# A change to a kernel

A Trainium2 kernel in raw Bass. Each change is traced through the code before it is run; then its result is given, and at the end why.

## The inputs

From the reference program:

~~~python
kernel_name = 'mk_conv_preact_d2_conv_nchw256_75f7cd'
~~~

The reference program's inputs, by name, type and shape:

~~~text
x: float32 [4, 256, 64, 64]
L0_conv_Wq: float32 [32, 256]
L0_conv_bq: float32 [32]
L0_conv_Wk: float32 [32, 256]
L0_conv_bk: float32 [32]
L0_conv_Wv: float32 [256, 256]
L0_conv_bv: float32 [256]
L0_conv_gamma: float32 [1]
L1_conv_w1: float32 [32, 256]
L1_conv_b1: float32 [32]
L1_conv_g1: float32 [32]
L1_conv_be1: float32 [32]
L1_conv_m1: float32 [32]
L1_conv_v1: float32 [32]
L1_conv_w2: float32 [256, 528]
L1_conv_b2: float32 [256]
L1_conv_g2: float32 [256]
L1_conv_be2: float32 [256]
L1_conv_m2: float32 [256]
L1_conv_v2: float32 [256]
~~~

## The kernel

This version passes the check below. Parts that the changes do not touch are left out, as marked.

~~~python
from contextlib import ExitStack
import concourse.bass as bass
from concourse import mybir
B, C, HW = 4, 256, 4096
CK = C // 8
MID = 32
PAIRS = MID * (MID + 1) // 2
P = 128
CH = 512
NCH = HW // CH
NT = HW // P
QT = CH // P
H2 = C // P
GROUP = 8
REM = PAIRS - 4 * P
W2C = 4 * P + 96
GN_EPS = 1e-5
BN_EPS = 1e-5
GN_MAX = 182.0
TINY = 1e-30
F16_TOP = 2.0 ** 15
QK_TOP = 2.0 ** 14
M_ROWS = (2.0 ** 14, 2.0 ** 3, 2.0 ** -8)
LO = 2.0 ** 11
EXP_SHIFT = 8.0
SLOTS = 4
LEAD = 5
V_BQ, V_BK, V_BV, V_GAMMA, V_B1, V_G1, V_BE1, V_M1, V_V1 = 0, 1, 2, 4, 5, 6, 7, 8, 9
V_B2, V_G2, V_BE2, V_M2, V_V2, V_FROW, V_N = 10, 12, 14, 16, 18, 20, 21
def build(nc, x, wq, wk, wv, w1, w2, vec, ident, gmean, sel, out):
    f32, f16 = mybir.dt.float32, mybir.dt.float16
    ACT = mybir.ActivationFunctionType
    ALU = mybir.AluOpType
    AX = mybir.AxisListType.X
    ds = bass.ds
    ctx = ExitStack()
    with ctx:
        def sb(name, shape, dt):
            return ctx.enter_context(nc.sbuf_tensor(name, shape, dt))
        def sem(name):
            return ctx.enter_context(nc.semaphore(name))
# ... lines 42 to 49 left out
        p32 = sb("p32", [P, SLOTS, CH], f32)
        ph = sb("ph", [P, SLOTS, CH], f16)
        pl = sb("pl", [P, SLOTS, CH], f16)
        mx = sb("mx", [P, NT, NCH], f32)
        nm = sb("nm", [P, QT], f32)
        mw = sb("mw", [P, 6], f32)
        r1 = sb("r1", [P, 2 * QT], f32)
        r2 = sb("r2", [P, QT], f32)
        mrow = sb("mrow", [P, QT, P], f16)
        rinv = sb("rinv", [P, QT], f32)
        ot = sb("ot", [P, QT, C], f32)
        bst = sb("bst", [P, H2, NCH, 6], f32)
# ... lines 62 to 82 left out
        idh = sb("idh", [P, P], f16)
        gm = sb("gm", [P, P], f32)
        ones = sb("ones", [P, P], f32)
# ... lines 86 to 95 left out
        bq = sb("bq", [96, 1], f32)
        bk = sb("bk", [96, 1], f32)
        esc = sb("esc", [P, 1], f32)
        eshift = sb("eshift", [P, 1], f32)
        vout = sb("vout", [P, H2], f32)
        gbv = sb("gbv", [P, H2], f32)
        s1a = sb("s1a", [P, 1], f32)
# ... lines 103 to 105 left out
        acc = [ctx.enter_context(nc.psum_tensor(f"acc{i}", [P, CH], f32)) for i in range(QT)]
        sps = [ctx.enter_context(nc.psum_tensor(f"sps{i}", [P, CH], f32)) for i in range(2)]
        tps = [ctx.enter_context(nc.psum_tensor(f"tps{i}", [P, CH], f32)) for i in range(2)]
# ... lines 109 to 128 left out
        t_free = sem("t_free")
        nm_ok = sem("nm_ok")
        m_pool = sem("m_pool")
        m_rows = sem("m_rows")
        m_mm = sem("m_mm")
        m_ok = sem("m_ok")
        s_mm = sem("s_mm")
        ph_ok, p32_ok, pl_ok = sem("ph_ok"), sem("p32_ok"), sem("pl_ok")
        p_free = sem("p_free")
        acc_mm = sem("acc_mm")
        rinv_ok = sem("rinv_ok")
        ot_ok = sem("ot_ok")
        o_mm = sem("o_mm")
        x1_ok = sem("x1_ok")
        bv_ok = sem("bv_ok")
# ... lines 144 to 148 left out
        og_free = [sem("og_free0"), sem("og_free1")]
        block = ctx.enter_context(nc.Block())
        class Steps:
            def __init__(self, eng, s, base=0):
                self.eng, self.s, self.base, self.n = eng, s, base, 0
            def __call__(self, ins):
                ins.then_inc(self.s, 1)
                self.n += 1
                self.eng.wait_ge(self.s, self.base + self.n)
        NLOADS = 9
        GN_STEPS = 7
        M_STEPS = 6
        xv = x.rearrange("b (h p) n -> b p h n", p=P)
        ov = out.rearrange("b (h p) n -> b p h n", p=P)
        R_BANK = [acc[1], acc[2], acc[3], tps[0], tps[1]]
        Y_BANK = acc[0]
        Z_BANK = sps
        (K_NQ, K_NK, K_PR, K_SUM, K_C2, K_A, K_BB, K_T, K_RS1, K_INV1, K_T1, K_YB, K_A2, K_AA, K_IA) = range(15)
        K_RV, K_RW, K_INV2, K_MX, K_U, K_W = 16, 18, 20, 22, 24, 26
        mark = {}
        def h_bank(c, k):
            return acc[2 * (c % 2) + k]
        @block.sync
        def _(sp):
            for dst, src in ((vs[:], vec), (wqn[:], wq), (wkn[:], wk), (wvn, wv), (w1n[:], w1), (w2n, w2), (idn[:], ident),
                             (gm[:], gmean), (selh[:], sel)):
                sp.dma_start(dst, src).then_inc(w_in, 16)
            for c in range(NCH):
                sp.dma_start(xs[:, :, c * CH:(c + 1) * CH], xv[0, :, :, c * CH:(c + 1) * CH]).then_inc(x_in[c], 16)
            def store(b, c):
                sp.wait_ge(res_ok, b * NCH + c + 1)
                sp.dma_start(ov[ds(b, 1), :, :, c * CH:(c + 1) * CH].rearrange("a p h n -> (a p) h n"),
                             og[:, c % 2]).then_inc(og_free[c % 2], 16)
            with sp.Fori(0, B - 1) as b:
                for c in range(NCH):
                    store(b, c)
                    sp.dma_start(xs[:, :, c * CH:(c + 1) * CH],
                                 xv[ds(b + 1, 1), :, :, c * CH:(c + 1) * CH].rearrange("a p h n -> (a p) h n")
                                 ).then_inc(x_in[c], 16)
            for c in range(NCH):
                store(B - 1, c)
            for par in range(2):
                sp.wait_ge(og_free[par], 16 * (B * NCH // 2 + 1))
        @block.vector
        def _(dve):
            V = nc.vector
            s = Steps(dve, set_dve)
            def col(k, n=1, p=P):
                return sc[0:p, k:k + n]
            def vc(k, n=1, p=P):
                return vs[0:p, k:k + n]
            carried = [0]
            def carry_wait():
                carried[0] = (carried[0] + 1) % 16
                V.memset(spare[:, carried[0]:carried[0] + 1], 0.0)
            def magnitude(o, v, least):
                s(V.scalar_tensor_tensor(o, v, -1.0, v, ALU.mult, ALU.max))
                s(V.tensor_scalar(o, o, least, None, ALU.add))
# ... lines 207 to 274 left out
            s(V.tensor_tensor(t2[:], t2[:], vc(V_BE2, 2), ALU.add))
            s(V.tensor_tensor(col(K_INV2, 2), col(K_INV2, 2), col(K_MX, 2), ALU.mult))
            s(V.tensor_scalar(sc2[:], col(K_INV2, 2), col(K_IA), None, ALU.mult))
            s(V.memset(eshift[:], EXP_SHIFT))
            mark["scaled"] = s.n
            dve.wait_ge(set_act, 1)
            V.tensor_tensor(wqT[:, 1], acc[0][:, 0:192].rearrange("p (h c) -> p h c", h=2), wqT[:, 0], ALU.subtract)
# ... lines 282 to 288 left out
            def moments(n):
                g = Steps(dve, gn_dve, n * GN_STEPS)
                dve.wait_ge(st_ok, n + 1)
                carry_wait()
                for h in range(H2):
                    last = V.bn_aggr(bag[:, h], bst[:, h].rearrange("p c k -> p (c k)"))
                g(last)
                g(V.tensor_tensor(gmq[:], bag[:, :, 0], bag[:, :, 0], ALU.mult))
                g(V.tensor_copy(gin[:, :, 0], bag[:, :, 0]))
                V.tensor_tensor(gin[:, :, 1], bag[:, :, 1], gmq[:], ALU.add).then_inc(gn_in, 1)
                dve.wait_ge(gn_pe, n + 1)
                g(V.tensor_copy(gsb[:].rearrange("p h k -> p (h k)"), sps[0][:, 0:4]))
                g(V.tensor_tensor(gmq[:], gsb[:, :, 0], gsb[:, :, 0], ALU.mult))
                g(V.tensor_tensor(gve[:], gsb[:, :, 1], gmq[:], ALU.subtract))
                g(V.tensor_scalar(gve[:], gve[:], 0.0, GN_EPS, ALU.max, ALU.add))
                V.tensor_copy(nbias[:], gsb[:, :, 0]).then_inc(gn_var, 1)
                dve.wait_ge(gn_pow, n + 1)
                dve.wait_ge(gn_var, n + 1)
                V.scalar_tensor_tensor(nbias[:], gsb[:, :, 0], -1.0, rstd[:], ALU.mult, ALU.mult).then_inc(gn_ok, 1)
                dve.wait_ge(gn_ok, n + 1)
            def normed(n, par, at):
                dve.wait_ge(xl_ok, n + 1)
                for h in range(H2):
                    last = V.tensor_scalar(xn[:, par, h], xs[:, h, at], rstd[:, h:h + 1], nbias[:, h:h + 1],
                                           ALU.mult, ALU.add)
                last.then_inc(xn_ok, 1)
            def project_low(n, c):
                at = slice(c * CH, (c + 1) * CH)
                dve.wait_ge(f_hi, n + 1)
                V.scalar_tensor_tensor(fst[64:96, at], sps[0][64:96, :], bq[64:96], fst[64:96, at],
                                       ALU.add, ALU.subtract).then_inc(f_lo, 1)
                dve.wait_ge(g_hi, n + 1)
                V.scalar_tensor_tensor(gst[32:64, at], sps[1][32:64, :], bk[32:64], gst[32:64, at],
                                       ALU.add, ALU.subtract).then_inc(g_lo, 1)
                for k in range(2):
                    dve.wait_ge(h_hi, 2 * n + k + 1)
                    t = c * QT + 2 * k
                    V.tensor_tensor(htl[:, t:t + 2], h_bank(c, k)[:].rearrange("p (t c) -> p t c", t=2),
                                    hth[:, t:t + 2, 0:C], ALU.subtract).then_inc(h_lo, 1)
            def piece_max(n, tile, c, par):
                dve.wait_ge(t_mm, n + 1)
                V.reduce_max(mx[:, ds(tile, 1), c], tps[par][:], AX).then_inc(t_free, 1)
            def tile_max(n, tile, k):
                dve.wait_ge(t_free, n + 2)
                carry_wait()
                V.tensor_reduce(nm[:, k:k + 1], mx[:, ds(tile, 1)], AX, ALU.max, negate=True).then_inc(nm_ok, 1)
            def finish_block(n, J, half_):
                dve.wait_ge(o_mm, 2 * n + half_ + 1)
                at = ds(J * CH, CH)
                V.scalar_tensor_tensor(xs[:, half_, at], tps[1 - half_][:], vout[:, half_:half_ + 1],
                                       xs[:, half_, at], ALU.mult, ALU.add).then_inc(x1_ok, 1)
            def stats(n, J, half_):
                dve.wait_ge(x1_ok, 2 * n + half_ + 1)
                return V.bn_stats(bst[:, half_, ds(J, 1)].rearrange("p a k -> p (a k)"), xs[:, half_, ds(J * CH, CH)])
            def group(b, J, q, maxima=True, finish=False, last=False):
                k = J * QT + q
                T = b * (NT * NCH) + J * NT + q * 8
                N = b * (NT * NCH) + (k + LEAD) * 8
                for u in range(8):
                    dve.wait_ge(p32_ok, T + u + 1)
                    V.tensor_tensor(pl[:, u % SLOTS], p32[:, u % SLOTS], ph[:, u % SLOTS],
                                    ALU.subtract).then_inc(pl_ok, 1)
                    if finish and u in (1, 2):
                        if u == 1:
                            dve.wait_ge(bv_ok, b + 1)
                        finish_block(b * NCH + J - 1, J - 1, u - 1)
                    if finish and u in (2, 3):
                        stats(b * NCH + J - 1, J - 1, u - 2)
                    if maxima:
                        piece_max(N + u, k + LEAD, u, u % 2)
                if last:
                    for j in range(QT):
                        if j + 1 < QT:
                            dve.wait_ge(acc_mm, (b * NCH + J) * (QT - 1) + j + 1)
                        else:
                            dve.wait_ge(p_free, SLOTS + T + 8)
                        V.reciprocal(rinv[:, j:j + 1], acc[j][:, C:C + 1]).then_inc(rinv_ok, 1)
                if maxima:
                    tile_max(N + 8, k + LEAD, (q + LEAD) % QT)
            def products(n, g, par):
                rows = P if g < 4 else 96
                dve.wait_ge(sel_mm, 5 * n + g + 1)
                dve.wait_ge(y_ok, n + 1)
                V.tensor_tensor(pb[0:rows, g], ybig[0:rows, par], R_BANK[g][0:rows, :],
                                ALU.mult).then_inc(pb_ok, 1)
            def product_low(n, g):
                dve.wait_ge(qh_ok, 5 * n + g + 1)
                if g < 4:
                    V.scalar_tensor_tensor(ql[:, g], qh[:, g], -LO, pb[:, g], ALU.mult,
                                           ALU.add).then_inc(ql_ok, 1)
                else:
                    V.scalar_tensor_tensor(qh[64:96, g], qh[64:96, g], -LO, pb[64:96, g], ALU.mult,
                                           ALU.add).then_inc(ql_ok, 1)
            def y_low(n, par):
                dve.wait_ge(yh_ok, n + 1)
                V.scalar_tensor_tensor(yst[32:64, par], yst[32:64, par], -LO, ybig[32:64, par], ALU.mult,
                                       ALU.add).then_inc(yl_ok, 1)
            with dve.Fori(0, B) as b:
                nb = b * (2 * NCH)
# ... lines 388 to 390 left out
                        last = V.bn_stats(bst[:, h, c], xs[:, h, c * CH:(c + 1) * CH])
                last.then_inc(st_ok, 1)
                moments(b * 2)
                normed(nb, 0, slice(0, CH))
                for c in range(NCH):
                    if c + 1 < NCH:
                        normed(nb + c + 1, (c + 1) % 2, slice((c + 1) * CH, (c + 2) * CH))
                    project_low(b * NCH + c, c)
                    if c:
                        for t in range(LEAD):
                            piece_max(b * (NT * NCH) + (c - 1) * LEAD + t, t, c - 1, ((c - 1) * LEAD + t) % 2)
                for t in range(LEAD):
                    piece_max(b * (NT * NCH) + (NCH - 1) * LEAD + t, t, NCH - 1, ((NCH - 1) * LEAD + t) % 2)
                for t in range(LEAD):
                    if t >= QT:
                        dve.wait_ge(m_rows, b * NT + t - QT + 1)
                    tile_max(b * (NT * NCH) + NCH * LEAD, t, t % QT)
                group(b, 0, 0)
                with dve.Fori(0, NCH - 2) as J:
                    for q in (1, 2):
                        group(b, J, q)
                    group(b, J, 3, last=True)
                    group(b, J + 1, 0, finish=True)
                for q in (1, 2):
                    group(b, NCH - 2, q)
                group(b, NCH - 2, 3, maxima=False, last=True)
                group(b, NCH - 1, 0, maxima=False, finish=True)
                for q in (1, 2):
                    group(b, NCH - 1, q, maxima=False)
                group(b, NCH - 1, 3, maxima=False, last=True)
                for h in range(H2):
                    finish_block(b * NCH + NCH - 1, NCH - 1, h)
                for h in range(H2):
                    last = stats(b * NCH + NCH - 1, NCH - 1, h)
                last.then_inc(st_ok, 1)
                moments(b * 2 + 1)
                for c in range(2):
                    normed(nb + NCH + c, c, slice(c * CH, (c + 1) * CH))
                y_low(b * NCH, 0)
                for c in range(NCH):
                    n = b * NCH + c
# ... lines 432 to 440 left out
                    products(n, 4, c % 2)
                    product_low(n, 3)
                    product_low(n, 4)
                    if c + 2 < NCH:
                        normed(nb + NCH + c + 2, c % 2, slice((c + 2) * CH, (c + 3) * CH))
        @block.gpsimd
        def _(pool):
            nc.gpsimd.memset(exps[:, 0:3], -0.5).then_inc(xl_ok, 2)
            nc.gpsimd.memset(exps[:, 3:4], 0.5).then_inc(t_free, 2)
            nc.gpsimd.memset(mrow[:, 0:1], 0.0).then_inc(p_free, SLOTS)
            nc.gpsimd.memset(mrow[:, 1:2], 0.0).then_inc(ot_ok, QT)
            nc.gpsimd.memset(mrow[:, 2:QT], 0.0).then_inc(m_ok, QT)
            nc.gpsimd.memset(hth[:, :, C:C + 1], 1.0).then_inc(og_free[0], 16)
            nc.gpsimd.memset(ones[:, 0:P // 2], 1.0).then_inc(og_free[1], 16)
            for i in range(3):
                nc.gpsimd.memset(mw[:, i:i + 1], M_ROWS[i])
                nc.gpsimd.memset(mw[:, 3 + i:4 + i], 1 / M_ROWS[i])
            nc.gpsimd.memset(ones[:, P // 2:], 1.0).then_inc(set_pool, 1)
            pool.wait_ge(set_pool, 1)
            pool.wait_ge(set_dve, mark["variances"])
            nc.gpsimd.tensor_tensor(sc[:, K_W:K_W + 3], sc[:, K_W:K_W + 3], exps[:, 0:3],
                                    ALU.pow).then_inc(set_pool, 1)
            pool.wait_ge(set_dve, mark["ratio"])
            nc.gpsimd.tensor_tensor(sc[0:96, K_A:K_A + 1], sc[0:96, K_T:K_T + 1], exps[0:96, 3:4],
                                    ALU.pow).then_inc(set_pool, 1)
            pool.wait_ge(set_dve, mark["square"])
            nc.gpsimd.tensor_tensor(sc[:, K_AA:K_AA + 1], sc[:, K_A2:K_A2 + 1], exps[:, 3:4],
                                    ALU.pow).then_inc(set_pool, 1)
            def power(n):
                pool.wait_ge(gn_var, n)
                nc.gpsimd.tensor_tensor(rstd[:], gve[:], exps[:, 0:2], ALU.pow).then_inc(gn_pow, 1)
            def low(n, c, at):
                pool.wait_ge(xh_ok, n + c + 1)
                pool.wait_ge(xn_ok, n + c + 1)
                for h in range(H2):
                    last = nc.gpsimd.tensor_tensor(xl[:, h, at], xn[:, c % 2, h], xh[:, h, at], ALU.subtract)
                last.then_inc(xl_ok, 1)
            def split_max(n, k):
                pool.wait_ge(nm_ok, n + 1)
                pool.wait_ge(m_ok, n + 1)
                step = Steps(pool, m_pool, n * M_STEPS)
                tt = nc.gpsimd.tensor_tensor
                m, rest_, part = mrow[:, k], nm[:, k:k + 1], r2[:, k:k + 1]
                for i in range(3):
                    new = m[:, 96 + i:97 + i]
                    ins = tt(new, rest_, mw[:, 3 + i:4 + i], ALU.mult)
                    if i == 2:
                        ins.then_inc(m_rows, 1)
                        break
                    step(ins)
                    step(tt(part, new, mw[:, i:i + 1], ALU.mult))
                    left = r1[:, 2 * k + i:2 * k + i + 1]
                    step(tt(left, rest_, part, ALU.subtract))
                    rest_ = left
            def residual(b, c):
                pool.wait_ge(z_ok, 2 * (b * NCH + c + 1))
                pool.wait_ge(og_free[c % 2], 16 * (b * (NCH // 2) + c // 2 + 1))
                for h in range(H2):
                    last = nc.gpsimd.tensor_tensor(og[:, c % 2, h], xs[:, h, c * CH:(c + 1) * CH],
                                                   zt[:, c % 2, h], ALU.add)
                last.then_inc(res_ok, 1)
            with pool.Fori(0, B) as b:
                power(b * 2 + 1)
                for c in range(NCH):
                    low(b * (2 * NCH), c, slice(c * CH, (c + 1) * CH))
                pool.wait_ge(set_pool, 1)
                pool.wait_ge(xh_ok, b * (2 * NCH) + NCH)
                pool.wait_ge(xn_ok, b * (2 * NCH) + NCH)
                for h in range(H2):
                    last = nc.gpsimd.tensor_scalar(xs[:, h], xs[:, h], 1.0, gbv[:, h:h + 1], ALU.mult, ALU.add)
                last.then_inc(bv_ok, 1)
                with pool.Fori(0, NT // QT) as jj:
                    for u in range(QT):
                        split_max(b * NT + jj * QT + u, u)
                power(b * 2 + 2)
                for c in range(2):
                    low(b * (2 * NCH) + NCH, c, slice(c * CH, (c + 1) * CH))
                for c in range(NCH):
                    if c + 2 < NCH:
                        low(b * (2 * NCH) + NCH, c + 2, slice((c + 2) * CH, (c + 3) * CH))
                    residual(b, c)
        @block.scalar
        def _(act):
            A = nc.scalar.activation
            act.wait_ge(set_pool, 1)
            act.wait_ge(set_dve, mark["zeros"])
            act.wait_ge(w_in, 16 * NLOADS)
            A(fst[96:P, :], gst[96:P, :], ACT.Identity, bias=vs[96:P, V_FROW:V_FROW + 1])
            act.wait_ge(set_pe, 3)
            A(wqT[:, 0], acc[0][:, 0:192].rearrange("p (h c) -> p h c", h=2), ACT.Copy)
            A(wkT[:, 0], acc[1][:, 0:192].rearrange("p (h c) -> p h c", h=2), ACT.Copy)
# ... lines 532 to 534 left out
            A(w2T[:, 0, 2:4], sps[1][:].rearrange("p (g c) -> p g c", g=2), ACT.Copy)
            A(w2r[:], tps[0][0:96, 0:C], ACT.Copy).then_inc(set_act, 1)
            act.wait_ge(set_act, 1)
            A(w2T[:, 2], w2T[:, 0], ACT.Copy, scale=1.0 / LO)
            A(w2r[64:96, :], w2r[64:96, :], ACT.Copy, scale=1.0 / LO).then_inc(set_act, 1)
            def high(n, at):
                for h in range(H2):
                    last = A(xh[:, h, at], xs[:, h, at], ACT.Identity, bias=nbias[:, h:h + 1],
                             scale=rstd[:, h:h + 1])
                last.then_inc(xh_ok, 1)
            def project_high(n, c):
                at = slice(c * CH, (c + 1) * CH)
                act.wait_ge(f_mm, n + 1)
                A(fst[0:96, at], sps[0][0:96, :], ACT.Identity, bias=bq[:]).then_inc(f_hi, 1)
                act.wait_ge(g_mm, n + 1)
                A(gst[0:96, at], sps[1][0:96, :], ACT.Identity, bias=bk[:]).then_inc(g_hi, 1)
                for k in range(2):
                    act.wait_ge(h_mm, 2 * n + k + 1)
                    t = c * QT + 2 * k
                    A(hth[:, t:t + 2, 0:C], h_bank(c, k)[:].rearrange("p (t c) -> p t c", t=2),
                      ACT.Copy).then_inc(h_hi, 1)
            def group(b, J, q, rows=True, last=False):
                k = J * QT + q
                T = b * (NT * NCH) + J * NT + q * 8
                for u in range(8):
                    act.wait_ge(s_mm, T + u + 1)
                    act.wait_ge(p_free, T + u + 1)
                    A(ph[:, u % SLOTS], sps[u % 2][:], ACT.Exp, bias=eshift[:], scale=esc[:]).then_inc(ph_ok, 1)
                    A(p32[:, u % SLOTS], sps[u % 2][:], ACT.Exp, bias=eshift[:], scale=esc[:]).then_inc(p32_ok, 1)
                    if rows and u == 4:
                        act.wait_ge(m_mm, b * NT + k + LEAD)
                        A(gst[96:99, ds((k + LEAD - 1) * P, P)], tps[0][96:99, 0:P], ACT.Copy).then_inc(m_ok, 1)
                if last:
                    for j in range(QT):
                        act.wait_ge(rinv_ok, (b * NCH + J) * QT + j + 1)
                        A(ot[:, j], acc[j][:, 0:C], ACT.Copy, scale=rinv[:, j:j + 1]).then_inc(ot_ok, 1)
            def y_high(n, par):
                act.wait_ge(y_mm, n + 1)
                A(ybig[:, par], Y_BANK[:], ACT.Relu, bias=t1a[:], scale=s1a[:]).then_inc(y_ok, 1)
                act.wait_ge(y_ok, n + 1)
                A(yst[:, par], ybig[0:64, par], ACT.Copy, scale=1.0 / LO).then_inc(yh_ok, 1)
            def product_high(n, g):
                rows = P if g < 4 else 96
                act.wait_ge(pb_ok, 5 * n + g + 1)
                A(qh[0:rows, g], pb[0:rows, g], ACT.Copy, scale=1.0 / LO).then_inc(qh_ok, 1)
            with act.Fori(0, B) as b:
                act.wait_ge(gn_ok, 2 * b + 1)
                high(0, slice(0, CH))
                for c in range(NCH):
                    if c + 1 < NCH:
                        high(0, slice((c + 1) * CH, (c + 2) * CH))
                    project_high(b * NCH + c, c)
                act.wait_ge(m_mm, b * NT + QT)
                A(gst[96:99, 0:CH], tps[0][96:99, :], ACT.Copy).then_inc(m_ok, QT)
                group(b, 0, 0)
                with act.Fori(0, NCH - 2) as J:
                    for q in (1, 2):
                        group(b, J, q)
                    group(b, J, 3, last=True)
                    group(b, J + 1, 0)
                for q in (1, 2):
                    group(b, NCH - 2, q)
                group(b, NCH - 2, 3, last=True)
                for q in (0, 1, 2):
                    group(b, NCH - 1, q, rows=False)
                group(b, NCH - 1, 3, rows=False, last=True)
                act.wait_ge(gn_ok, 2 * b + 2)
                for c in range(2):
                    high(0, slice(c * CH, (c + 1) * CH))
                y_high(b * NCH, 0)
                for c in range(NCH):
                    n = b * NCH + c
# ... lines 607 to 611 left out
                    for h in range(H2):
                        act.wait_ge(z_mm, 2 * n + h + 1)
                        if c >= 2:
                            act.wait_ge(res_ok, n - 1)
                        A(zt[:, c % 2, h], Z_BANK[h][:], ACT.Relu, bias=t2[:, h:h + 1],
                          scale=sc2[:, h:h + 1]).then_inc(z_ok, 1)
                    if c + 2 < NCH:
                        high(0, slice((c + 2) * CH, (c + 3) * CH))
        @block.tensor
        def _(pe):
            mm = nc.tensor.matmul
            pe.wait_ge(w_in, 16 * NLOADS)
            pe.wait_ge(set_pool, 1)
            pe.wait_ge(set_dve, mark["bounds"])
            mm(acc[0][:, 0:1], ones[0:CK, :], sc[0:CK, K_PR:K_PR + 1], start=True, stop=True).then_inc(set_pe, 1)
            pe.wait_ge(set_dve, mark["squares"])
            mm(acc[1][:, 0:1], ones[0:MID, :], sc[0:MID, K_YB:K_YB + 1], start=True, stop=True).then_inc(set_pe, 1)
            pe.wait_ge(set_dve, mark["scaled"])
            tr = nc.tensor.transpose
# ... lines 631 to 644 left out
            def three(out, wT, at, cols):
                for i in range(H2):
                    for w, v in ((0, xh), (0, xl), (1, xh)):
                        last = mm(out, wT[:, w, i, cols], v[:, i, at], start=(i == 0 and w == 0 and v is xh),
                                  stop=(i == H2 - 1 and w == 1))
                return last
            def moments(n):
                pe.wait_ge(gn_in, n + 1)
                mm(sps[0][:, 0:4], gm[:], gin[:].rearrange("p h k -> p (h k)"), start=True,
                   stop=True).then_inc(gn_pe, 1)
            def project(b, c):
# ... lines 656 to 664 left out
                for k in range(2):
# ... lines 666 to 673 left out
                    last.then_inc(h_mm, 1)
            def piece(n, tile, c, par):
                pe.wait_ge(t_free, n + 1)
                mm(tps[par][:], gst[0:96, ds(tile * P, P)], fst[0:96, c * CH:(c + 1) * CH], start=True,
                   stop=True).then_inc(t_mm, 1)
            def scores(T, tile, J, par, first=False):
                if not first:
                    pe.wait_ge(p32_ok, T - 1)
                mm(sps[par][:], fst[:, tile * P:(tile + 1) * P], gst[:, ds(J * CH, CH)], start=True,
                   stop=True).then_inc(s_mm, 1)
            def transposed(n, h):
                pe.wait_ge(ot_ok, QT * (n + 2))
                for j in range(QT):
                    last = tr(tps[1 - h][:, j * P:(j + 1) * P], ot[:, j, h * P:(h + 1) * P], idn[:])
                last.then_inc(o_mm, 1)
            def group(b, J, q, maxima=True, rows=True, finish=False, end=False):
                k = J * QT + q
                T = b * (NT * NCH) + J * NT + q * 8
                N = b * (NT * NCH) + (k + LEAD) * 8
                for u in range(8):
                    t = q * 8 + u
                    if t + 2 < NT:
                        scores(T + u + 2, t + 2, J, u % 2)
                    elif not end:
                        if t + 2 == NT:
                            pe.wait_ge(m_ok, b * NT + (J + 2) * QT + QT)
                        scores(T + u + 2, t + 2 - NT, J + 1, u % 2)
                    slot = u % SLOTS
                    pe.wait_ge(ph_ok, T + u + 1)
                    for j in range(QT):
                        if t == 0:
                            pe.wait_ge(ot_ok, (b * NCH + J) * QT + j + 1)
                        w = ph[:, slot, j * P:(j + 1) * P]
                        mm(acc[j][:, 0:C + 1], w, hth[:, t], start=(t == 0), stop=False)
                        mm(acc[j][:, 0:C], w, htl[:, t], start=False, stop=False)
                    pe.wait_ge(pl_ok, T + u + 1)
                    for j in range(QT):
                        last = mm(acc[j][:, 0:C + 1], pl[:, slot, j * P:(j + 1) * P], hth[:, t], start=False,
                                  stop=(t == NT - 1))
                        if t == NT - 1 and j + 1 < QT:
                            last.then_inc(acc_mm, 1)
                    last.then_inc(p_free, 1)
                    if rows and u == 4:
                        tile = k + LEAD - 1
                        if maxima:
                            pe.wait_ge(t_free, N + u + 1)
                        pe.wait_ge(m_rows, b * NT + tile + 1)
                        mm(tps[0][:, 0:P], mrow[:, (q + LEAD - 1) % QT], idh[:], start=True,
                           stop=True).then_inc(m_mm, 1)
                        pe.wait_ge(m_ok, b * NT + tile + 1 + QT)
                    if finish and u in (1, 2):
                        n = b * NCH + J - 1
                        if maxima:
                            pe.wait_ge(t_free, N + u + 1)
                        transposed(n, u - 1)
                        pe.wait_ge(x1_ok, 2 * n + u)
                    if maxima:
                        piece(N + u, k + LEAD, u, u % 2)
            def project_y(b, c):
                n = b * NCH + c
                pe.wait_ge(xl_ok, b * (2 * NCH) + NCH + c + 3)
                if c:
                    pe.wait_ge(y_ok, n)
                three(Y_BANK[:], w1T, slice(c * CH, (c + 1) * CH), slice(0, P)).then_inc(y_mm, 1)
            def select(n, par):
                pe.wait_ge(yl_ok, n + 1)
                for g in range(5):
                    cols = slice(g * P, min((g + 1) * P, W2C))
                    rows = P if g < 4 else 96
                    mm(R_BANK[g][0:rows, :], selh[:, cols], yst[:, par], start=True, stop=True).then_inc(sel_mm, 1)
            with pe.Fori(0, B) as b:
                moments(2 * b)
# ... lines 746 to 808 left out
def kernel(x, L0_conv_Wq, L0_conv_bq, L0_conv_Wk, L0_conv_bk, L0_conv_Wv, L0_conv_bv, L0_conv_gamma,
# ... lines 810 to 816 left out
    def column(i, c):
        lo, hi = sorted((c, (c + i) % MID))
        return base[hi - lo] + lo
# ... lines 820 to 829 left out
        at = 4 * P + r * 32
# ... lines 831 to 835 left out
    for k, v in ((V_BQ, L0_conv_bq), (V_BK, L0_conv_bk)):
        vec[:96, k] = np.tile(np.asarray(v), 3)
    vec[:, V_GAMMA] = np.asarray(L0_conv_gamma)[0]
    for k, v in ((V_B1, L1_conv_b1), (V_G1, L1_conv_g1), (V_BE1, L1_conv_be1), (V_M1, L1_conv_m1),
                 (V_V1, L1_conv_v1)):
        vec[:, k] = np.tile(np.asarray(v), 4)
# ... lines 842 to 845 left out
    arrays = {
        "x": np.ascontiguousarray(np.asarray(x).reshape(B, C, HW)),
        "wq": np.tile(np.asarray(L0_conv_Wq), (3, 1)),
        "wk": np.tile(np.asarray(L0_conv_Wk), (3, 1)),
        "wv": np.ascontiguousarray(np.asarray(L0_conv_Wv).reshape(H2, P, C).transpose(1, 0, 2)),
        "w1": np.tile(np.asarray(L1_conv_w1), (4, 1)),
# ... lines 852 to 858 left out
    args = [nc.dram_tensor(k, a.shape, mybir.dt.from_np(a.dtype), kind="ExternalInput").ap()
            for k, a in arrays.items()]
    args.append(nc.dram_tensor("out", (B, C, HW), mybir.dt.float32, kind="ExternalOutput").ap())
# ... lines 862 to 865 left out
~~~

## The check

Each version is built for the chip and then run in the instruction-level simulator with its race detector on. The run must end, and the outputs must be finite and agree with the reference within bounds. A version can fail by a data race, a semaphore race, a deadlock, NaN or inf, wrong values, a read of memory that it has not written, or a refusal by the build. The simulator fills memory that was never written with NaN and refuses most reads of bytes that still belong to an earlier tile.

## Change 1, to the kernel above

~~~diff
--- before.py
+++ after.py
@@ -52,9 +52,10 @@
         pl = sb("pl", [P, SLOTS, CH], f16)
         mx = sb("mx", [P, NT, NCH], f32)
         nm = sb("nm", [P, QT], f32)
-        mw = sb("mw", [P, 6], f32)
-        r1 = sb("r1", [P, 2 * QT], f32)
+        mw = sb("mw", [P, 7, QT], f32)
+        r1 = sb("r1", [P, 2, QT], f32)
         r2 = sb("r2", [P, QT], f32)
+        r3 = sb("r3", [P, QT], f32)
         mrow = sb("mrow", [P, QT, P], f16)
         rinv = sb("rinv", [P, QT], f32)
         ot = sb("ot", [P, QT, C], f32)
@@ -96,7 +97,6 @@
         bq = sb("bq", [96, 1], f32)
         bk = sb("bk", [96, 1], f32)
         esc = sb("esc", [P, 1], f32)
-        eshift = sb("eshift", [P, 1], f32)
         vout = sb("vout", [P, H2], f32)
         gbv = sb("gbv", [P, H2], f32)
         s1a = sb("s1a", [P, 1], f32)
@@ -137,7 +137,8 @@
         p_free = sem("p_free")
         acc_mm = sem("acc_mm")
         rinv_ok = sem("rinv_ok")
-        ot_ok = sem("ot_ok")
+        ot_act = sem("ot_act")
+        ot_dve = sem("ot_dve")
         o_mm = sem("o_mm")
         x1_ok = sem("x1_ok")
         bv_ok = sem("bv_ok")
@@ -157,7 +158,7 @@
                 self.eng.wait_ge(self.s, self.base + self.n)
         NLOADS = 9
         GN_STEPS = 7
-        M_STEPS = 6
+        M_STEPS = 7
         xv = x.rearrange("b (h p) n -> b p h n", p=P)
         ov = out.rearrange("b (h p) n -> b p h n", p=P)
         R_BANK = [acc[1], acc[2], acc[3], tps[0], tps[1]]
@@ -275,7 +276,8 @@
             s(V.tensor_tensor(t2[:], t2[:], vc(V_BE2, 2), ALU.add))
             s(V.tensor_tensor(col(K_INV2, 2), col(K_INV2, 2), col(K_MX, 2), ALU.mult))
             s(V.tensor_scalar(sc2[:], col(K_INV2, 2), col(K_IA), None, ALU.mult))
-            s(V.memset(eshift[:], EXP_SHIFT))
+            s(V.tensor_scalar(mw[:, 6], mw[:, 0], 0.0, col(K_C2), ALU.mult, ALU.add))
+            s(V.tensor_scalar(mw[:, 6], mw[:, 6], EXP_SHIFT, None, ALU.mult))
             mark["scaled"] = s.n
             dve.wait_ge(set_act, 1)
             V.tensor_tensor(wqT[:, 1], acc[0][:, 0:192].rearrange("p (h c) -> p h c", h=2), wqT[:, 0], ALU.subtract)
@@ -340,7 +342,18 @@
             def stats(n, J, half_):
                 dve.wait_ge(x1_ok, 2 * n + half_ + 1)
                 return V.bn_stats(bst[:, half_, ds(J, 1)].rearrange("p a k -> p (a k)"), xs[:, half_, ds(J * CH, CH)])
-            def group(b, J, q, maxima=True, finish=False, last=False):
+            def divide(b, J):
+                n = b * NCH + J
+                for j in range(QT):
+                    if j + 1 < QT:
+                        dve.wait_ge(acc_mm, n * (QT - 1) + j + 1)
+                    else:
+                        dve.wait_ge(p_free, SLOTS + (n + 1) * NT)
+                    V.reciprocal(rinv[:, j:j + 1], acc[j][:, C:C + 1]).then_inc(rinv_ok, 1)
+                for j in (2, 3):
+                    dve.wait_ge(rinv_ok, n * QT + j + 1)
+                    V.tensor_scalar(ot[:, j], acc[j][:, 0:C], rinv[:, j:j + 1], None, ALU.mult).then_inc(ot_dve, 1)
+            def group(b, J, q, maxima=True, finish=False):
                 k = J * QT + q
                 T = b * (NT * NCH) + J * NT + q * 8
                 N = b * (NT * NCH) + (k + LEAD) * 8
@@ -348,6 +361,8 @@
                     dve.wait_ge(p32_ok, T + u + 1)
                     V.tensor_tensor(pl[:, u % SLOTS], p32[:, u % SLOTS], ph[:, u % SLOTS],
                                     ALU.subtract).then_inc(pl_ok, 1)
+                    if finish and u == 0:
+                        divide(b, J - 1)
                     if finish and u in (1, 2):
                         if u == 1:
                             dve.wait_ge(bv_ok, b + 1)
@@ -356,13 +371,6 @@
                         stats(b * NCH + J - 1, J - 1, u - 2)
                     if maxima:
                         piece_max(N + u, k + LEAD, u, u % 2)
-                if last:
-                    for j in range(QT):
-                        if j + 1 < QT:
-                            dve.wait_ge(acc_mm, (b * NCH + J) * (QT - 1) + j + 1)
-                        else:
-                            dve.wait_ge(p_free, SLOTS + T + 8)
-                        V.reciprocal(rinv[:, j:j + 1], acc[j][:, C:C + 1]).then_inc(rinv_ok, 1)
                 if maxima:
                     tile_max(N + 8, k + LEAD, (q + LEAD) % QT)
             def products(n, g, par):
@@ -391,41 +399,43 @@
                         last = V.bn_stats(bst[:, h, c], xs[:, h, c * CH:(c + 1) * CH])
                 last.then_inc(st_ok, 1)
                 moments(b * 2)
-                normed(nb, 0, slice(0, CH))
-                for c in range(NCH):
-                    if c + 1 < NCH:
-                        normed(nb + c + 1, (c + 1) % 2, slice((c + 1) * CH, (c + 2) * CH))
+                for c in range(2):
+                    normed(nb + c, c, slice(c * CH, (c + 1) * CH))
+                for c in range(NCH):
+                    if c + 2 < NCH:
+                        normed(nb + c + 2, c % 2, slice((c + 2) * CH, (c + 3) * CH))
                     project_low(b * NCH + c, c)
                     if c:
                         for t in range(LEAD):
                             piece_max(b * (NT * NCH) + (c - 1) * LEAD + t, t, c - 1, ((c - 1) * LEAD + t) % 2)
                 for t in range(LEAD):
                     piece_max(b * (NT * NCH) + (NCH - 1) * LEAD + t, t, NCH - 1, ((NCH - 1) * LEAD + t) % 2)
-                for t in range(LEAD):
-                    if t >= QT:
-                        dve.wait_ge(m_rows, b * NT + t - QT + 1)
+                dve.wait_ge(t_free, b * (NT * NCH) + NCH * LEAD + 2)
+                carry_wait()
+                V.tensor_reduce(nm[:, 0:QT], mx[:, 0:QT], AX, ALU.max, negate=True).then_inc(nm_ok, QT)
+                for t in range(QT, LEAD):
+                    dve.wait_ge(m_rows, b * NT + t - QT + 1)
                     tile_max(b * (NT * NCH) + NCH * LEAD, t, t % QT)
                 group(b, 0, 0)
                 with dve.Fori(0, NCH - 2) as J:
-                    for q in (1, 2):
+                    for q in (1, 2, 3):
                         group(b, J, q)
-                    group(b, J, 3, last=True)
                     group(b, J + 1, 0, finish=True)
                 for q in (1, 2):
                     group(b, NCH - 2, q)
-                group(b, NCH - 2, 3, maxima=False, last=True)
+                group(b, NCH - 2, 3, maxima=False)
                 group(b, NCH - 1, 0, maxima=False, finish=True)
-                for q in (1, 2):
+                for q in (1, 2, 3):
                     group(b, NCH - 1, q, maxima=False)
-                group(b, NCH - 1, 3, maxima=False, last=True)
+                divide(b, NCH - 1)
                 for h in range(H2):
                     finish_block(b * NCH + NCH - 1, NCH - 1, h)
                 for h in range(H2):
                     last = stats(b * NCH + NCH - 1, NCH - 1, h)
                 last.then_inc(st_ok, 1)
                 moments(b * 2 + 1)
-                for c in range(2):
-                    normed(nb + NCH + c, c, slice(c * CH, (c + 1) * CH))
+                for c in range(3):
+                    normed(nb + NCH + c, c % 2, slice(c * CH, (c + 1) * CH))
                 y_low(b * NCH, 0)
                 for c in range(NCH):
                     n = b * NCH + c
@@ -441,20 +451,21 @@
                     products(n, 4, c % 2)
                     product_low(n, 3)
                     product_low(n, 4)
-                    if c + 2 < NCH:
-                        normed(nb + NCH + c + 2, c % 2, slice((c + 2) * CH, (c + 3) * CH))
+                    if c + 3 < NCH:
+                        normed(nb + NCH + c + 3, (c + 3) % 2, slice((c + 3) * CH, (c + 4) * CH))
         @block.gpsimd
         def _(pool):
             nc.gpsimd.memset(exps[:, 0:3], -0.5).then_inc(xl_ok, 2)
             nc.gpsimd.memset(exps[:, 3:4], 0.5).then_inc(t_free, 2)
             nc.gpsimd.memset(mrow[:, 0:1], 0.0).then_inc(p_free, SLOTS)
-            nc.gpsimd.memset(mrow[:, 1:2], 0.0).then_inc(ot_ok, QT)
+            nc.gpsimd.memset(mrow[:, 1:2], 0.0).then_inc(ot_act, 2)
+            nc.gpsimd.memset(ones[:, 0:P // 4], 1.0).then_inc(ot_dve, 2)
             nc.gpsimd.memset(mrow[:, 2:QT], 0.0).then_inc(m_ok, QT)
             nc.gpsimd.memset(hth[:, :, C:C + 1], 1.0).then_inc(og_free[0], 16)
-            nc.gpsimd.memset(ones[:, 0:P // 2], 1.0).then_inc(og_free[1], 16)
+            nc.gpsimd.memset(ones[:, P // 4:P // 2], 1.0).then_inc(og_free[1], 16)
             for i in range(3):
-                nc.gpsimd.memset(mw[:, i:i + 1], M_ROWS[i])
-                nc.gpsimd.memset(mw[:, 3 + i:4 + i], 1 / M_ROWS[i])
+                nc.gpsimd.memset(mw[:, i], M_ROWS[i])
+                nc.gpsimd.memset(mw[:, 3 + i], 1 / M_ROWS[i])
             nc.gpsimd.memset(ones[:, P // 2:], 1.0).then_inc(set_pool, 1)
             pool.wait_ge(set_pool, 1)
             pool.wait_ge(set_dve, mark["variances"])
@@ -478,20 +489,23 @@
             def split_max(n, k):
                 pool.wait_ge(nm_ok, n + 1)
                 pool.wait_ge(m_ok, n + 1)
+                wide = k.stop - k.start
                 step = Steps(pool, m_pool, n * M_STEPS)
                 tt = nc.gpsimd.tensor_tensor
-                m, rest_, part = mrow[:, k], nm[:, k:k + 1], r2[:, k:k + 1]
+                def wt(i):
+                    return mw[:, i, 0:wide]
+                step(tt(r3[:, k], nm[:, k], wt(6), ALU.add))
+                rest_ = r3[:, k]
                 for i in range(3):
-                    new = m[:, 96 + i:97 + i]
-                    ins = tt(new, rest_, mw[:, 3 + i:4 + i], ALU.mult)
+                    part = mrow[:, k, 96 + i]
+                    ins = tt(part, rest_, wt(3 + i), ALU.mult)
                     if i == 2:
-                        ins.then_inc(m_rows, 1)
+                        ins.then_inc(m_rows, wide)
                         break
                     step(ins)
-                    step(tt(part, new, mw[:, i:i + 1], ALU.mult))
-                    left = r1[:, 2 * k + i:2 * k + i + 1]
-                    step(tt(left, rest_, part, ALU.subtract))
-                    rest_ = left
+                    step(tt(r2[:, k], part, wt(i), ALU.mult))
+                    step(tt(r1[:, i, k], rest_, r2[:, k], ALU.subtract))
+                    rest_ = r1[:, i, k]
             def residual(b, c):
                 pool.wait_ge(z_ok, 2 * (b * NCH + c + 1))
                 pool.wait_ge(og_free[c % 2], 16 * (b * (NCH // 2) + c // 2 + 1))
@@ -509,15 +523,16 @@
                 for h in range(H2):
                     last = nc.gpsimd.tensor_scalar(xs[:, h], xs[:, h], 1.0, gbv[:, h:h + 1], ALU.mult, ALU.add)
                 last.then_inc(bv_ok, 1)
-                with pool.Fori(0, NT // QT) as jj:
+                split_max(b * NT + QT - 1, slice(0, QT))
+                with pool.Fori(1, NT // QT) as jj:
                     for u in range(QT):
-                        split_max(b * NT + jj * QT + u, u)
+                        split_max(b * NT + jj * QT + u, slice(u, u + 1))
                 power(b * 2 + 2)
-                for c in range(2):
+                for c in range(3):
                     low(b * (2 * NCH) + NCH, c, slice(c * CH, (c + 1) * CH))
                 for c in range(NCH):
-                    if c + 2 < NCH:
-                        low(b * (2 * NCH) + NCH, c + 2, slice((c + 2) * CH, (c + 3) * CH))
+                    if c + 3 < NCH:
+                        low(b * (2 * NCH) + NCH, c + 3, slice((c + 3) * CH, (c + 4) * CH))
                     residual(b, c)
         @block.scalar
         def _(act):
@@ -537,7 +552,7 @@
             act.wait_ge(set_act, 1)
             A(w2T[:, 2], w2T[:, 0], ACT.Copy, scale=1.0 / LO)
             A(w2r[64:96, :], w2r[64:96, :], ACT.Copy, scale=1.0 / LO).then_inc(set_act, 1)
-            def high(n, at):
+            def high(at):
                 for h in range(H2):
                     last = A(xh[:, h, at], xs[:, h, at], ACT.Identity, bias=nbias[:, h:h + 1],
                              scale=rstd[:, h:h + 1])
@@ -553,21 +568,23 @@
                     t = c * QT + 2 * k
                     A(hth[:, t:t + 2, 0:C], h_bank(c, k)[:].rearrange("p (t c) -> p t c", t=2),
                       ACT.Copy).then_inc(h_hi, 1)
-            def group(b, J, q, rows=True, last=False):
+            def divide(b, J):
+                for j in (0, 1):
+                    act.wait_ge(rinv_ok, (b * NCH + J) * QT + j + 1)
+                    A(ot[:, j], acc[j][:, 0:C], ACT.Copy, scale=rinv[:, j:j + 1]).then_inc(ot_act, 1)
+            def group(b, J, q, rows=True, finish=False):
                 k = J * QT + q
                 T = b * (NT * NCH) + J * NT + q * 8
                 for u in range(8):
                     act.wait_ge(s_mm, T + u + 1)
                     act.wait_ge(p_free, T + u + 1)
-                    A(ph[:, u % SLOTS], sps[u % 2][:], ACT.Exp, bias=eshift[:], scale=esc[:]).then_inc(ph_ok, 1)
-                    A(p32[:, u % SLOTS], sps[u % 2][:], ACT.Exp, bias=eshift[:], scale=esc[:]).then_inc(p32_ok, 1)
+                    A(ph[:, u % SLOTS], sps[u % 2][:], ACT.Exp, scale=esc[:]).then_inc(ph_ok, 1)
+                    A(p32[:, u % SLOTS], sps[u % 2][:], ACT.Exp, scale=esc[:]).then_inc(p32_ok, 1)
+                    if finish and u == 1:
+                        divide(b, J - 1)
                     if rows and u == 4:
                         act.wait_ge(m_mm, b * NT + k + LEAD)
                         A(gst[96:99, ds((k + LEAD - 1) * P, P)], tps[0][96:99, 0:P], ACT.Copy).then_inc(m_ok, 1)
-                if last:
-                    for j in range(QT):
-                        act.wait_ge(rinv_ok, (b * NCH + J) * QT + j + 1)
-                        A(ot[:, j], acc[j][:, 0:C], ACT.Copy, scale=rinv[:, j:j + 1]).then_inc(ot_ok, 1)
             def y_high(n, par):
                 act.wait_ge(y_mm, n + 1)
                 A(ybig[:, par], Y_BANK[:], ACT.Relu, bias=t1a[:], scale=s1a[:]).then_inc(y_ok, 1)
@@ -579,28 +596,28 @@
                 A(qh[0:rows, g], pb[0:rows, g], ACT.Copy, scale=1.0 / LO).then_inc(qh_ok, 1)
             with act.Fori(0, B) as b:
                 act.wait_ge(gn_ok, 2 * b + 1)
-                high(0, slice(0, CH))
-                for c in range(NCH):
-                    if c + 1 < NCH:
-                        high(0, slice((c + 1) * CH, (c + 2) * CH))
+                for c in range(2):
+                    high(slice(c * CH, (c + 1) * CH))
+                for c in range(NCH):
+                    if c + 2 < NCH:
+                        high(slice((c + 2) * CH, (c + 3) * CH))
                     project_high(b * NCH + c, c)
                 act.wait_ge(m_mm, b * NT + QT)
                 A(gst[96:99, 0:CH], tps[0][96:99, :], ACT.Copy).then_inc(m_ok, QT)
                 group(b, 0, 0)
                 with act.Fori(0, NCH - 2) as J:
-                    for q in (1, 2):
+                    for q in (1, 2, 3):
                         group(b, J, q)
-                    group(b, J, 3, last=True)
-                    group(b, J + 1, 0)
-                for q in (1, 2):
+                    group(b, J + 1, 0, finish=True)
+                for q in (1, 2, 3):
                     group(b, NCH - 2, q)
-                group(b, NCH - 2, 3, last=True)
-                for q in (0, 1, 2):
+                group(b, NCH - 1, 0, rows=False, finish=True)
+                for q in (1, 2, 3):
                     group(b, NCH - 1, q, rows=False)
-                group(b, NCH - 1, 3, rows=False, last=True)
+                divide(b, NCH - 1)
                 act.wait_ge(gn_ok, 2 * b + 2)
-                for c in range(2):
-                    high(0, slice(c * CH, (c + 1) * CH))
+                for c in range(3):
+                    high(slice(c * CH, (c + 1) * CH))
                 y_high(b * NCH, 0)
                 for c in range(NCH):
                     n = b * NCH + c
@@ -615,8 +632,8 @@
                             act.wait_ge(res_ok, n - 1)
                         A(zt[:, c % 2, h], Z_BANK[h][:], ACT.Relu, bias=t2[:, h:h + 1],
                           scale=sc2[:, h:h + 1]).then_inc(z_ok, 1)
-                    if c + 2 < NCH:
-                        high(0, slice((c + 2) * CH, (c + 3) * CH))
+                    if c + 3 < NCH:
+                        high(slice((c + 3) * CH, (c + 4) * CH))
         @block.tensor
         def _(pe):
             mm = nc.tensor.matmul
@@ -682,7 +699,8 @@
                 mm(sps[par][:], fst[:, tile * P:(tile + 1) * P], gst[:, ds(J * CH, CH)], start=True,
                    stop=True).then_inc(s_mm, 1)
             def transposed(n, h):
-                pe.wait_ge(ot_ok, QT * (n + 2))
+                pe.wait_ge(ot_act, 2 * (n + 2))
+                pe.wait_ge(ot_dve, 2 * (n + 2))
                 for j in range(QT):
                     last = tr(tps[1 - h][:, j * P:(j + 1) * P], ot[:, j, h * P:(h + 1) * P], idn[:])
                 last.then_inc(o_mm, 1)
@@ -698,14 +716,32 @@
                         if t + 2 == NT:
                             pe.wait_ge(m_ok, b * NT + (J + 2) * QT + QT)
                         scores(T + u + 2, t + 2 - NT, J + 1, u % 2)
+                    if rows and u == 4:
+                        tile = k + LEAD - 1
+                        if maxima:
+                            pe.wait_ge(t_free, N + u + 1)
+                        pe.wait_ge(m_rows, b * NT + tile + 1)
+                        mm(tps[0][:, 0:P], mrow[:, (q + LEAD - 1) % QT], idh[:], start=True,
+                           stop=True).then_inc(m_mm, 1)
+                    if finish and u in (1, 2):
+                        n = b * NCH + J - 1
+                        if maxima:
+                            pe.wait_ge(t_free, N + u + 1)
+                        transposed(n, u - 1)
                     slot = u % SLOTS
                     pe.wait_ge(ph_ok, T + u + 1)
                     for j in range(QT):
                         if t == 0:
-                            pe.wait_ge(ot_ok, (b * NCH + J) * QT + j + 1)
+                            pe.wait_ge(ot_act if j < 2 else ot_dve, (b * NCH + J) * 2 + j % 2 + 1)
                         w = ph[:, slot, j * P:(j + 1) * P]
                         mm(acc[j][:, 0:C + 1], w, hth[:, t], start=(t == 0), stop=False)
                         mm(acc[j][:, 0:C], w, htl[:, t], start=False, stop=False)
+                    if rows and u == 4:
+                        pe.wait_ge(m_ok, b * NT + tile + 1 + QT)
+                    if finish and u in (1, 2):
+                        pe.wait_ge(x1_ok, 2 * n + u)
+                    if maxima:
+                        piece(N + u, k + LEAD, u, u % 2)
                     pe.wait_ge(pl_ok, T + u + 1)
                     for j in range(QT):
                         last = mm(acc[j][:, 0:C + 1], pl[:, slot, j * P:(j + 1) * P], hth[:, t], start=False,
@@ -713,22 +749,6 @@
                         if t == NT - 1 and j + 1 < QT:
                             last.then_inc(acc_mm, 1)
                     last.then_inc(p_free, 1)
-                    if rows and u == 4:
-                        tile = k + LEAD - 1
-                        if maxima:
-                            pe.wait_ge(t_free, N + u + 1)
-                        pe.wait_ge(m_rows, b * NT + tile + 1)
-                        mm(tps[0][:, 0:P], mrow[:, (q + LEAD - 1) % QT], idh[:], start=True,
-                           stop=True).then_inc(m_mm, 1)
-                        pe.wait_ge(m_ok, b * NT + tile + 1 + QT)
-                    if finish and u in (1, 2):
-                        n = b * NCH + J - 1
-                        if maxima:
-                            pe.wait_ge(t_free, N + u + 1)
-                        transposed(n, u - 1)
-                        pe.wait_ge(x1_ok, 2 * n + u)
-                    if maxima:
-                        piece(N + u, k + LEAD, u, u % 2)
             def project_y(b, c):
                 n = b * NCH + c
                 pe.wait_ge(xl_ok, b * (2 * NCH) + NCH + c + 3)
~~~

### Trace

1. The diff, in order.
- `mw` becomes [P,7,QT], `r1` [P,2,QT], and `r3` is new; `eshift` goes.
- `ot_ok` splits into `ot_act` and `ot_dve`; `M_STEPS` goes 6 to 7.
- DVE setup writes `mw[:, 6]` in two steps.
- DVE gains `divide`, called at u == 0 of a `finish` group.
- Phase one runs `normed` two ahead, phase two three ahead; the first four tile maxima become one `tensor_reduce` with `nm_ok` + QT.
- Pool memsets give 2 to each `ot_*`; `split_max` takes a slice, with one wide call per batch and then 28 narrow ones.
- ACT `high`, `divide` and Exp without bias.
- PE waits on `ot_act`/`ot_dve`, and moves the row matmul, the transposes and `piece` inside `group`.

2. Setup: does `mw[:, 6]` have its sources? It reads `mw[:, 0]` (Pool memset before the `set_pool` increment) and `col(K_C2)`. The surrounding inverse columns come from Pool powers, which follow those memsets on Pool, but the DVE waits for them are in left-out lines. Shapes are [P,4] with a [P,1] scalar, legal for DVE. Pool's first use of `wt(6)` lies behind `nm_ok`, itself many DVE steps later. Nothing printed is wrong here.

3. `normed` two ahead in phase one: `normed(nb+2)` waits `xl_ok >= nb+3`. With 2 seeded, that is `low(0)` complete, so slot 0 of `xn` is free. `low(0)` needs `xn_ok` 1 and `xh_ok` 1, both issued up front. No cycle.

4. Phase two: `normed` for c=2 waits `xl_ok >= nb+NCH+3`, the completion of that phase's `low(0)`. At the end of c=0, `normed(3)` waits for `low(1)`, which Pool issues before `residual(0)`. `low(3)` precedes `residual(0)` and needs `normed(3)` and `high(3)`, both at the end of iteration 0. ACT waits for `res_ok` only from c=2, for residual 0. This closes.

5. `divide`. At block J+1, u=0, DVE waits `p_free >= SLOTS + (n+1)*NT`, given by the last PE tile of block J. PE at t=0 waits `ot_act` at 2(bNCH+J)+1 and +2, and `ot_dve` likewise. The seeds of 2 let block 0 through; for block 1, `ot_act >= 3` means the first ACT copy of block 0. ACT reaches its divide after the Exps of u=1, which need score T+2 (issued by PE at u=7 of the previous group) and p_free T+2. `acc[2]` is released by `ot_dve` 3, `acc[3]` by 4. The reciprocal of bank j precedes ACT's copy through `rinv_ok`. Ordered.

6. PE reorder at u=1 of a finish group: `transposed` waits `ot_act >= 2*(n+2)`; for n=0 that is 4, both copies. `x1_ok` comes from DVE after its `pl` of u=1, which needs only `p32_ok`. `piece` waits `t_free` N+u+1, the maximum taken two pieces back. PE waiting for `pl_ok` after these does not block DVE. At u=4 the row matmul, ACT's copy after its u=4 Exps and the `m_ok` wait also form no cycle.

7. The combined reduce: `nm[:, 0:QT]` gets [P,4] from `mx[:, 0:QT]`, [P,4,8], and `nm_ok` goes 0 to 4 in batch 0. For t=4, DVE waits `m_rows >= 1` before rewriting `nm[:, 0:1]`. The wide split adds 4 to `m_rows`, so that wait passes only after the wide split finishes. It therefore depends on Pool finishing `split_max(b*NT + QT - 1, slice(0, QT))`.

8. That call at b=0 has n = 0*32 + 3 = 3. `pool.wait_ge(nm_ok, 4)` passes, and `pool.wait_ge(m_ok, 4)` passes by the seed QT = 4. Next comes `step = Steps(pool, m_pool, n * M_STEPS)`, so the base is 3*7 = 21. Does `m_pool` stand at 21 by then? The steps in one call are one for `r3`, then three for i=0 and three for i=1: 7 in all, matching `M_STEPS`. In the old code calls 0, 1 and 2 had each given six, so call n found `m_pool` at 6n. Now there is no call with n = 0, 1 or 2.

9. So `step(tt(r3[:, k], nm[:, k], wt(6), ALU.add))` does `ins.then_inc(self.s, 1)`, which raises `m_pool` from 0 to 1, then `self.eng.wait_ge(self.s, self.base + self.n)`, which asks for 22. Could something else raise it? The printed Pool seeds go to `xl_ok`, `t_free`, `p_free`, `ot_act`, `ot_dve`, `m_ok`, `og_free` and `set_pool`, never to `m_pool`. Every printed increment of `m_pool` is through this `step` on Pool, and Pool is the engine held. The old code's first wait was 1 with a base of 0, so it fits a start at zero.

10. Does the increment carry the tile width instead? Only the last instruction does: `ins.then_inc(m_rows, wide)`. `Steps` adds a fixed 1. The base error would return each batch too: 29 calls give 203, while n advances by 32, or 224.

11. Consequences: `m_rows` stays at 0. DVE stops at `dve.wait_ge(m_rows, b * NT + t - QT + 1)` for 1. ACT's wait for `m_mm >= 4` needs the row transposes, whose PE lines are left out but which consume `mrow`. SP stays in `store(0, 0)` on `res_ok`.

12. Remaining places. `mrow[:, k, 96 + i]` is a [P,4] strided fp16 view, and slots 0 to 3 are free by the `m_ok` wait. `r1[:, i, k]` has no overlap between i values. Dropping the Exp bias moves the shift into the maximum row through `mw[:, 6]`; its value rests on K_C2, whose lines are left out, and it is not reached.

13. Ranking: the numerical question of the shift lies behind the hang and may be harmless. No unordered access was found before Pool's first wide split. The wait for 22 on a semaphore that stands at 1 fails on every schedule in batch 0. The forecast is a deadlock on Pool, with DVE, ACT and SP stalled behind it.

Verdict before the run: it deadlocks (chance of passing: 3 in 100).

### Result

The version deadlocked.

~~~text
DeadlockException: Deadlock detected!
simulate(): machine quiescent with 8 timeline(s) still parked — deadlock:
  Core 0: PL waits for an instruction of its own.
  The program has branches, so an instruction said to be still to come may never run.
  Core 0: PL is stuck at I-2243 (TensorTensor, kernel.py:501): m_pool (Sem135) is 1 and must be >= 22. PL I-2235 (TensorTensor, kernel.py:497) adds 1 on each pass of its loop, and PL is stuck in that loop at I-2243; 34 more instructions would add to it.
  Core 0: SP is stuck at I-7059 (FusedRegOps, just before kernel.py:181): res_ok (Sem161) is 0 and must be >= 1. PL I-2462 (TensorTensor, kernel.py:513) would add 1, but comes 107 instructions after I-2243, where PL is stuck; 7 more instructions would add to it.
  Core 0: PE is stuck at I-4341 (Matmult, kernel.py:782): m_rows (Sem136) is 0 and must be >= 1. PL I-2267 (TensorTensor, kernel.py:501) would add 4, but comes 13 instructions after I-2243, where PL is stuck; 4 more instructions would add to it.
  Core 0: DVE is stuck at I-766 (EventSemaphore, just before kernel.py:204): m_rows (Sem136) is 0 and must be >= 1. PL I-2267 (TensorTensor, kernel.py:501) would add 4, but comes 13 instructions after I-2243, where PL is stuck; 4 more instructions would add to it.
  Core 0: ACT is stuck at I-2734 (EventSemaphore, just before kernel.py:606): m_mm (Sem137) is 0 and must be >= 4. PE I-4341 (Matmult, kernel.py:782) would add 1, but PE is stuck at it; 11 more in
~~~

## Trying a fix

Steps 8 to 10 found it: the wide call's base, 3 * 7 = 21, makes Pool ask `m_pool` for 22 while it holds 1. A repair can count calls, 29 per batch, separately from tiles. The narrow calls and later batches share the slip, so both call sites pass an index.

~~~diff
--- before.py
+++ after.py
@@ -487,9 +487,9 @@
                     last = nc.gpsimd.tensor_tensor(xl[:, h, at], xn[:, c % 2, h], xh[:, h, at], ALU.subtract)
                 last.then_inc(xl_ok, 1)
-            def split_max(n, k):
+            def split_max(n, call, k):
                 pool.wait_ge(nm_ok, n + 1)
                 pool.wait_ge(m_ok, n + 1)
                 wide = k.stop - k.start
-                step = Steps(pool, m_pool, n * M_STEPS)
+                step = Steps(pool, m_pool, call * M_STEPS)
                 tt = nc.gpsimd.tensor_tensor
                 def wt(i):
@@ -524,8 +524,8 @@
                     last = nc.gpsimd.tensor_scalar(xs[:, h], xs[:, h], 1.0, gbv[:, h:h + 1], ALU.mult, ALU.add)
                 last.then_inc(bv_ok, 1)
-                split_max(b * NT + QT - 1, slice(0, QT))
+                split_max(b * NT + QT - 1, b * (NT - QT + 1), slice(0, QT))
                 with pool.Fori(1, NT // QT) as jj:
                     for u in range(QT):
-                        split_max(b * NT + jj * QT + u, slice(u, u + 1))
+                        split_max(b * NT + jj * QT + u, b * (NT - QT + 1) + jj * QT + u - QT + 1, slice(u, u + 1))
                 power(b * 2 + 2)
                 for c in range(3):
~~~

The wide call now has base 203b and the narrow calls 203b + 7 through 203b + 196, so each base equals the steps already taken; the last batch ends at 812. The tile counts for `nm_ok`, `m_ok` and `m_rows` stay as they were. The remaining risk is what the hang hid: the shift through `mw[:, 6]`, which rests on left-out lines for K_C2, and the reordered PE work. Those orders recount cleanly, so a pass is likely. Chance of passing: 82 in 100.

The patched version passed the check.

The run confirms that the base was the fault and that the shift through `mw[:, 6]` and the reordered PE group pass the check; no run tested either of those alone, and the patched version was not run on a chip. The patch cures the fault: every wait on `m_pool` stays, at a count that arrives. It adds no order and gives up no part of the change.

## Why change 1 failed

The deciding rule comes from the code: the count that a wait asks for must be reachable from increments that do not themselves stand behind it. Before the change these lines were protected because each tile had its own call, so one `n` counted both the tiles and the calls already made. A chip would hang too (not run); the Trainium skill's page "Debugging Trainium Hangs" lists unsatisfiable semaphore waits as a cause.

The trace in hindsight. The forecast of a deadlock was right, and steps 8 and 9 decided it; both hold. Step 10's totals, 203 increments a batch against 224, hold as well. Step 11's stalls match the message, which also shows PE itself held on `m_rows`. Step 2 rested partly on left-out DVE waits and step 12 on left-out lines for K_C2. The patched version keeps the shift through `mw[:, 6]`, the split `ot_act`/`ot_dve` and the reordered PE group, so the simulator accepts them; that settles nothing about the chip.

To carry over. When several calls are merged into one, recompute separately each counter that was derived from the call index: per-tile semaphores still advance by the width, while per-call step semaphores advance by one call's steps.
